# Logit-maximum phase: last chunk's scaling moved from ScalarE into VectorE's fold, an extra guard on the hot ring, and group bounds loaded ahead into registers

A Trainium2 kernel in raw Bass, reviewed for correctness before it was run.

## The reference

~~~python
import numpy as np
import jax
import jax.numpy as jnp
def _softmax(x, axis=-1):
    return jax.nn.softmax(x, axis=axis)
def _gelu(x):
    return jax.nn.gelu(x, approximate=True)
def _silu(x):
    return jax.nn.silu(x)
def _sigmoid(x):
    return jax.nn.sigmoid(x)
def _layernorm(x, axis=-1, eps=1e-05):
    m = jnp.mean(x, axis=axis, keepdims=True)
    v = jnp.var(x, axis=axis, keepdims=True)
    return (x - m) / jnp.sqrt(v + eps)
def _scatter_add(tgt, idx, src, axis=0):
    return tgt.at[idx].add(src)
def _segment_sum(src, seg, n):
    return jax.ops.segment_sum(src, seg, n)
kernel_name = 'mk_gnn_resnorm_d4_gnn_r16_a83871'
def setup_inputs(seed: int=0):
    np.random.seed(seed)
    _w = jnp.asarray
    def _rec_inputs():
        import jax
        import jax.numpy as jnp
        _gk = jax.random.key(seed)
        x = -0.0003713 + 1 * jax.random.normal(jax.random.fold_in(_gk, 1), (3125, 256), jnp.float32)
        src = jax.random.randint(jax.random.fold_in(_gk, 2), (100000,), 0, 3125, jnp.int32)
        dst = jnp.minimum((3125 * jax.random.uniform(jax.random.fold_in(_gk, 3), (100000,)) ** 2.0).astype(jnp.int32), 49999)
        _o = jnp.argsort(dst, stable=True)
        src = src[_o]
        dst = dst[_o]
        edge_attr_128 = -5.16925e-05 + 1.00005 * jax.random.normal(jax.random.fold_in(_gk, 12), (100000, 128), jnp.float32)
        edge_weight = jax.random.uniform(jax.random.fold_in(_gk, 14), (100000,), jnp.float32, 0.0, 0.999998)
        edge_weight_n2 = jax.random.uniform(jax.random.fold_in(_gk, 15), (100000,), jnp.float32, 0.0, 0.999998)
        return (x, src, dst, edge_attr_128, edge_weight, edge_weight_n2)
    x, src, dst, edge_attr_128, edge_weight, edge_weight_n2 = _rec_inputs()
    def _L0_gnn_setup():
        import jax, jax.numpy as jnp
        import numpy as np
        N = 3125
        E = 50000
        D = 256
        def gcn_conv(x, W, src, dst, n):
            h = x @ W
            ones = jnp.ones(src.shape[0], dtype=h.dtype)
            deg = jax.ops.segment_sum(ones, dst, num_segments=n)
            dinv = jnp.where(deg > 0, jax.lax.rsqrt(deg), 0.0)
            norm = dinv[src] * dinv[dst]
            msgs = h[src] * norm[:, None]
            return jax.ops.segment_sum(msgs, dst, num_segments=n)
        key = jax.random.key(seed)
        k1, k2, k3, k4 = jax.random.split(key, 4)
        x = jax.random.normal(k1, (N, D), dtype=jnp.float32)
        edge_index = jax.random.randint(k2, (2, E), 0, N, dtype=jnp.int64)
        scale = 1.0 / np.sqrt(D)
        W1 = jax.random.normal(k3, (D, D), dtype=jnp.float32) * scale
        W2 = jax.random.normal(k4, (D, D), dtype=jnp.float32) * scale
        return {'x': x, 'edge_index': edge_index, 'W1': W1, 'W2': W2}
    _L0_gnn_all = _L0_gnn_setup()
    _L0_gnn_in = {k: v for k, v in _L0_gnn_all.items() if k in ('W1', 'W2')}
    del _L0_gnn_all
    def _L1_gnn_setup():
        import jax, jax.numpy as jnp
        import numpy as np
        N_NODES = 3125
        N_EDGES = 50000
        IN_DIM = 256
        OUT_DIM = 256
        HEADS = 1
        EDGE_DIM = 128
        NEG_SLOPE = 0.01
        key = jax.random.key(seed)
        ks = jax.random.split(key, 8)
        x = jax.random.normal(ks[0], (N_NODES, IN_DIM), dtype=jnp.float32)
        edge_index = jax.random.randint(ks[1], (2, N_EDGES), 0, N_NODES, dtype=jnp.int64)
        edge_attr = jax.random.normal(ks[2], (N_EDGES, EDGE_DIM), dtype=jnp.float32)
        hc = HEADS * OUT_DIM
        Wn = jax.random.normal(ks[3], (hc, IN_DIM), dtype=jnp.float32) / np.sqrt(IN_DIM)
        bn = jnp.zeros((hc,), dtype=jnp.float32)
        We = jax.random.normal(ks[4], (hc, EDGE_DIM), dtype=jnp.float32) / np.sqrt(EDGE_DIM)
        be = jnp.zeros((hc,), dtype=jnp.float32)
        attn = jax.random.normal(ks[5], (1, HEADS, OUT_DIM), dtype=jnp.float32) * np.sqrt(2.0 / (HEADS * OUT_DIM + 1))
        return {'x': x, 'edge_index': edge_index, 'edge_attr': edge_attr, 'Wn': Wn, 'bn': bn, 'We': We, 'be': be, 'attn': attn}
    _L1_gnn_all = _L1_gnn_setup()
    _L1_gnn_in = {k: v for k, v in _L1_gnn_all.items() if k in ('Wn', 'bn', 'We', 'be', 'attn')}
    del _L1_gnn_all
    def _L2_gnn_setup():
        import jax, jax.numpy as jnp
        import numpy as np
        N_NODES = 6250
        N_EDGES = 50000
        DIM = 256
        EPS = 1e-05
        key = jax.random.key(seed)
        ks = jax.random.split(key, 12)
        H = DIM
        s = 1.0 / np.sqrt(H)
        s2 = 1.0 / np.sqrt(2 * H)
        return {'feat': jax.random.normal(ks[0], (N_NODES, DIM), dtype=jnp.float32), 'src': jax.random.randint(ks[1], (N_EDGES,), 0, N_NODES, dtype=jnp.int32), 'dst': jax.random.randint(ks[2], (N_EDGES,), 0, N_NODES, dtype=jnp.int32), 'iw': jax.random.uniform(ks[3], (N_EDGES,), dtype=jnp.float32), 'ow': jax.random.uniform(ks[4], (N_EDGES,), dtype=jnp.float32), 'gamma': jnp.ones((DIM,), jnp.float32), 'beta': jnp.zeros((DIM,), jnp.float32), 'W_in': jax.random.uniform(ks[5], (H, H), jnp.float32, -s, s), 'b_in': jax.random.uniform(ks[6], (H,), jnp.float32, -s, s), 'W_out': jax.random.uniform(ks[7], (H, H), jnp.float32, -s, s), 'b_out': jax.random.uniform(ks[8], (H,), jnp.float32, -s, s), 'W_x2i': jax.random.uniform(ks[9], (2 * H, 2 * H), jnp.float32, -s2, s2), 'b_x2i': jax.random.uniform(ks[10], (2 * H,), jnp.float32, -s2, s2), 'W_h2h': jax.random.uniform(ks[11], (H, 2 * H), jnp.float32, -s, s)}
    _L2_gnn_all = _L2_gnn_setup()
    _L2_gnn_in = {k: v for k, v in _L2_gnn_all.items() if k in ('gamma', 'beta', 'W_in', 'b_in', 'W_out', 'b_out', 'W_x2i', 'b_x2i', 'W_h2h')}
    del _L2_gnn_all
    def _L3_gnn_setup():
        import jax, jax.numpy as jnp
        import numpy as np
        N_NODES = 6250
        N_EDGES = 100000
        IN_DIM = 256
        HID0 = 128
        HID1 = 64
        def _glorot(key, shape):
            fan_in, fan_out = (shape[0], shape[1])
            lim = (6.0 / (fan_in + fan_out)) ** 0.5
            return jax.random.uniform(key, shape, jnp.float32, -lim, lim)
        def gcn_conv(x, edge_index, W, b):
            n = x.shape[0]
            loop = jnp.arange(n, dtype=edge_index.dtype)
            row = jnp.concatenate([edge_index[0], loop])
            col = jnp.concatenate([edge_index[1], loop])
            deg = jax.ops.segment_sum(jnp.ones_like(col, jnp.float32), col, num_segments=n)
            dis = jnp.where(deg > 0, jax.lax.rsqrt(jnp.maximum(deg, 1e-12)), 0.0)
            norm = dis[row] * dis[col]
            h = x @ W
            msg = h[row] * norm[:, None]
            out = jax.ops.segment_sum(msg, col, num_segments=n)
            return out + b
        key = jax.random.key(seed)
        ks = jax.random.split(key, 8)
        x = jax.random.normal(ks[0], (N_NODES, IN_DIM), jnp.float32)
        edge_index = jax.random.randint(ks[1], (2, N_EDGES), 0, N_NODES, jnp.int32)
        return {'x': x, 'edge_index': edge_index, 'W_conv': _glorot(ks[2], (IN_DIM, HID0)), 'b_conv': jnp.zeros((HID0,), jnp.float32), 'W_lin': _glorot(ks[3], (HID0, HID1)), 'b_lin': jnp.zeros((HID1,), jnp.float32), 'W_dec1': _glorot(ks[4], (HID1, HID0)), 'b_dec1': jnp.zeros((HID0,), jnp.float32), 'W_dec2': _glorot(ks[5], (HID0, IN_DIM)), 'b_dec2': jnp.zeros((IN_DIM,), jnp.float32)}
    _L3_gnn_all = _L3_gnn_setup()
    _L3_gnn_in = {k: v for k, v in _L3_gnn_all.items() if k in ('W_conv', 'b_conv', 'W_lin', 'b_lin', 'W_dec1', 'b_dec1', 'W_dec2', 'b_dec2')}
    del _L3_gnn_all
    return {'x': x, 'src': src, 'dst': dst, 'edge_attr_128': edge_attr_128, 'edge_weight': edge_weight, 'edge_weight_n2': edge_weight_n2, 'L0_gnn_W1': _L0_gnn_in['W1'], 'L0_gnn_W2': _L0_gnn_in['W2'], 'L1_gnn_Wn': _L1_gnn_in['Wn'], 'L1_gnn_bn': _L1_gnn_in['bn'], 'L1_gnn_We': _L1_gnn_in['We'], 'L1_gnn_be': _L1_gnn_in['be'], 'L1_gnn_attn': _L1_gnn_in['attn'], 'L2_gnn_gamma': _L2_gnn_in['gamma'], 'L2_gnn_beta': _L2_gnn_in['beta'], 'L2_gnn_W_in': _L2_gnn_in['W_in'], 'L2_gnn_b_in': _L2_gnn_in['b_in'], 'L2_gnn_W_out': _L2_gnn_in['W_out'], 'L2_gnn_b_out': _L2_gnn_in['b_out'], 'L2_gnn_W_x2i': _L2_gnn_in['W_x2i'], 'L2_gnn_b_x2i': _L2_gnn_in['b_x2i'], 'L2_gnn_W_h2h': _L2_gnn_in['W_h2h'], 'L3_gnn_W_conv': _L3_gnn_in['W_conv'], 'L3_gnn_b_conv': _L3_gnn_in['b_conv'], 'L3_gnn_W_lin': _L3_gnn_in['W_lin'], 'L3_gnn_b_lin': _L3_gnn_in['b_lin'], 'L3_gnn_W_dec1': _L3_gnn_in['W_dec1'], 'L3_gnn_b_dec1': _L3_gnn_in['b_dec1'], 'L3_gnn_W_dec2': _L3_gnn_in['W_dec2'], 'L3_gnn_b_dec2': _L3_gnn_in['b_dec2']}
def reference(x, src, dst, edge_attr_128, edge_weight, edge_weight_n2, L0_gnn_W1, L0_gnn_W2, L1_gnn_Wn, L1_gnn_bn, L1_gnn_We, L1_gnn_be, L1_gnn_attn, L2_gnn_gamma, L2_gnn_beta, L2_gnn_W_in, L2_gnn_b_in, L2_gnn_W_out, L2_gnn_b_out, L2_gnn_W_x2i, L2_gnn_b_x2i, L2_gnn_W_h2h, L3_gnn_W_conv, L3_gnn_b_conv, L3_gnn_W_lin, L3_gnn_b_lin, L3_gnn_W_dec1, L3_gnn_b_dec1, L3_gnn_W_dec2, L3_gnn_b_dec2):
    import jax
    import jax.numpy as jnp
    def _L0_gnn_ref(x, edge_index, W1, W2):
        import jax, jax.numpy as jnp
        import numpy as np
        N = 3125
        E = 50000
        D = 256
        def gcn_conv(x, W, src, dst, n):
            h = x @ W
            ones = jnp.ones(src.shape[0], dtype=h.dtype)
            deg = jax.ops.segment_sum(ones, dst, num_segments=n)
            dinv = jnp.where(deg > 0, jax.lax.rsqrt(deg), 0.0)
            norm = dinv[src] * dinv[dst]
            msgs = h[src] * norm[:, None]
            return jax.ops.segment_sum(msgs, dst, num_segments=n)
        n = x.shape[0]
        loops = jnp.arange(n, dtype=edge_index.dtype)
        src = jnp.concatenate([edge_index[0], loops])
        dst = jnp.concatenate([edge_index[1], loops])
        h = gcn_conv(x, W1, src, dst, n)
        h = jax.nn.relu(h)
        return gcn_conv(h, W2, src, dst, n)
    def _L1_gnn_ref(x, edge_index, edge_attr, Wn, bn, We, be, attn):
        import jax, jax.numpy as jnp
        import numpy as np
        N_NODES = 3125
        N_EDGES = 50000
        IN_DIM = 256
        OUT_DIM = 256
        HEADS = 1
        EDGE_DIM = 128
        NEG_SLOPE = 0.01
        N = x.shape[0]
        H, C = (attn.shape[1], attn.shape[2])
        src, dst = (edge_index[0], edge_index[1])
        h = x @ Wn.T + bn
        e = edge_attr @ We.T + be
        xj = h[src].reshape(-1, H, C)
        ee = e.reshape(-1, H, C)
        a = jax.nn.leaky_relu(jnp.sum((xj + ee) * attn, axis=-1), NEG_SLOPE)
        m = jax.ops.segment_max(a, dst, num_segments=N)
        a = jnp.exp(a - m[dst])
        denom = jax.ops.segment_sum(a, dst, num_segments=N)
        a = a / (denom[dst] + 1e-16)
        msg = (xj * a[..., None]).reshape(-1, H * C)
        out = jax.ops.segment_sum(msg, dst, num_segments=N)
        return jax.nn.relu(out)
    def _L2_gnn_ref(feat, src, dst, iw, ow, gamma, beta, W_in, b_in, W_out, b_out, W_x2i, b_x2i, W_h2h):
        import jax, jax.numpy as jnp
        import numpy as np
        N_NODES = 6250
        N_EDGES = 50000
        DIM = 256
        EPS = 1e-05
        N = feat.shape[0]
        num_steps = 1
        mean = jnp.mean(feat, axis=0)
        var = jnp.var(feat, axis=0)
        h = (feat - mean) * jax.lax.rsqrt(var + EPS) * gamma + beta
        for _ in range(num_steps):
            feat_in = h @ W_in + b_in
            feat_out = h @ W_out + b_out
            a_in = jax.ops.segment_sum(feat_in[src] * iw[:, None], dst, num_segments=N)
            a_out = jax.ops.segment_sum(feat_out[dst] * ow[:, None], src, num_segments=N)
            a = jnp.concatenate((a_in, a_out), axis=1)
            xi = a @ W_x2i + b_x2i
            hh = h @ W_h2h
            i_i, i_n = jnp.split(xi, 2, axis=1)
            h_i, h_n = jnp.split(hh, 2, axis=1)
            input_gate = jax.nn.sigmoid(i_i + h_i)
            new_gate = jnp.tanh(i_n + h_n)
            h = new_gate + input_gate * (h - new_gate)
        return h
    def _L3_gnn_ref(x, edge_index, W_conv, b_conv, W_lin, b_lin, W_dec1, b_dec1, W_dec2, b_dec2):
        import jax, jax.numpy as jnp
        import numpy as np
        N_NODES = 6250
        N_EDGES = 100000
        IN_DIM = 256
        HID0 = 128
        HID1 = 64
        def _glorot(key, shape):
            fan_in, fan_out = (shape[0], shape[1])
            lim = (6.0 / (fan_in + fan_out)) ** 0.5
            return jax.random.uniform(key, shape, jnp.float32, -lim, lim)
        def gcn_conv(x, edge_index, W, b):
            n = x.shape[0]
            loop = jnp.arange(n, dtype=edge_index.dtype)
            row = jnp.concatenate([edge_index[0], loop])
            col = jnp.concatenate([edge_index[1], loop])
            deg = jax.ops.segment_sum(jnp.ones_like(col, jnp.float32), col, num_segments=n)
            dis = jnp.where(deg > 0, jax.lax.rsqrt(jnp.maximum(deg, 1e-12)), 0.0)
            norm = dis[row] * dis[col]
            h = x @ W
            msg = h[row] * norm[:, None]
            out = jax.ops.segment_sum(msg, col, num_segments=n)
            return out + b
        h = gcn_conv(x, edge_index, W_conv, b_conv)
        h = jax.nn.relu(h)
        z = h @ W_lin + b_lin
        d = jax.nn.relu(z @ W_dec1 + b_dec1)
        out = d @ W_dec2 + b_dec2
        return out
    edge_index = jnp.stack([src, dst])
    x = _layernorm(x + _L0_gnn_ref(x, edge_index, L0_gnn_W1, L0_gnn_W2), axis=-1)
    x = _layernorm(x + _L1_gnn_ref(x, edge_index, edge_attr_128, L1_gnn_Wn, L1_gnn_bn, L1_gnn_We, L1_gnn_be, L1_gnn_attn), axis=-1)
    x = _layernorm(x + _L2_gnn_ref(x, src, dst, edge_weight, edge_weight_n2, L2_gnn_gamma, L2_gnn_beta, L2_gnn_W_in, L2_gnn_b_in, L2_gnn_W_out, L2_gnn_b_out, L2_gnn_W_x2i, L2_gnn_b_x2i, L2_gnn_W_h2h), axis=-1)
    x = _layernorm(x + _L3_gnn_ref(x, edge_index, L3_gnn_W_conv, L3_gnn_b_conv, L3_gnn_W_lin, L3_gnn_b_lin, L3_gnn_W_dec1, L3_gnn_b_dec1, L3_gnn_W_dec2, L3_gnn_b_dec2), axis=-1)
    return x
_drawn_inputs = setup_inputs
def setup_inputs(seed=0):
    import zlib
    import numpy as np
    out = dict(_drawn_inputs(seed))
    spreads = {'L1_gnn_bn': (0.0, 0.1),
     'L1_gnn_be': (0.0, 0.8),
     'L2_gnn_gamma': (1.0, 0.2),
     'L2_gnn_beta': (0.0, 0.1),
     'L3_gnn_b_conv': (0.0, 0.1),
     'L3_gnn_b_lin': (0.0, 0.1),
     'L3_gnn_b_dec1': (0.0, 0.1),
     'L3_gnn_b_dec2': (0.0, 0.1)}
    factors = {'L2_gnn_b_x2i': 7.795}
    for name, (base, spread) in spreads.items():
        noise = np.random.default_rng([zlib.crc32(name.encode()), seed]).standard_normal(out[name].shape)
        drawn = base * np.exp(spread * noise) if base else spread * noise
        out[name] = jnp.asarray(drawn.astype(out[name].dtype))
    for name, factor in factors.items():
        out[name] = (out[name] * factor).astype(out[name].dtype)
    return out
~~~

## The kernel before

This version passed the check below.

Parts that the change does not touch are left out, as marked.

~~~python
import concourse.bass as bass
from concourse import mybir
from contextlib import ExitStack
fp32 = mybir.dt.float32
bf16 = mybir.dt.bfloat16
i32 = mybir.dt.int32
fp32r = mybir.dt.float32r
ALU = mybir.AluOpType
ACT = mybir.ActivationFunctionType
AX = mybir.AxisListType
ds = bass.ds
N = 3125
E = 100000
D = 256
DE = 128
P = 125
NB = N // P
EC = E // P
L = 128
BUCKETS = NB * NB
HALF = NB // 5
G = 2 * HALF
RING = 4
PARTS = 5
W = G // PARTS
S = 128
NU = E // L + NB * HALF + 2 * NB
NG = -(-NU // 2)
NT = NG // RING + 1
NGA = (NT + 2) * RING
NUA = 2 * NGA
FILL, FILLS = 33, 8
NCA = HALF * (FILL * (-(-(NUA - FILL * FILLS) // FILL)) + FILL * FILLS)
NCW = -(-HALF * NUA // L) * L
F = 8
SRC, DST, WIN, WOUT, EDGE, PAIRS = range(6)
PW = P + 1
ONE = P + 1
VOID = -(1.0 + 49024.0 / 2 ** 23)
TS = 128
BIG = 1.0e30
MID = NUA // 2
UNROLL = 8
MAGIC = 12582912.0
EXACT = 4096
TOP = -4096
HEAVY = 32
assert E // (EXACT + 1) <= HEAVY
EPS = 1e-5
EVEN = (slice(0, 112), slice(112, P))
class Steps:
    def __init__(self, sems, unroll, amount=1, i0=0, head=0):
        self.sems, self.unroll, self.amount, self.i0, self.head = sems, unroll, amount, i0, head
    def begin(self, eng):
# ... lines 55 to 71 left out
    def freed(self, eng, i, j):
        eng.wait_ge(self.sem(j), self._count(i, j) * self.amount + self.head)
class Chain:
    def __init__(self, eng, sem, start=0):
        self.eng, self.sem, self.start, self.n = eng, sem, start, 0
    def wait(self):
# ... lines 78 to 83 left out
class Scope:
    def __init__(self, nc, ctx, tag):
        self.nc, self.ctx, self.tag = nc, ctx, tag
        self.sems = []
        self.regs = {}
    def sb(self, name, shape, dt=fp32):
        return self.ctx.enter_context(self.nc.sbuf_tensor(f"{self.tag}_{name}", shape, dt))
    def ps(self, name, shape, dt=fp32):
        return self.ctx.enter_context(self.nc.psum_tensor(f"{self.tag}_{name}", shape, dt))
    def sem(self, name):
        self.sems.append(self.ctx.enter_context(self.nc.semaphore(f"{self.tag}_{name}")))
        return self.sems[-1]
    def registers(self, eng, name):
        if (eng, name) not in self.regs:
            self.regs[eng, name] = [self.ctx.enter_context(eng.register(f"{self.tag}_{name}{n}")) for n in range(G)]
        return self.regs[eng, name]
    def steps(self, name, slots=2, unroll=5, amount=1, head=0):
        return Steps([self.sem(f"{name}{s}") for s in range(slots)], unroll, amount, head=head)
def clear_semaphores(nc, scope):
    with nc.Block() as block:
        @block.gpsimd
        def _(pool):
            numbers = sorted(sem.num for sem in scope.sems)
            first = [n for n in numbers if n - 1 not in numbers]
            last = [n for n in numbers if n + 1 not in numbers]
            for a, b in zip(first, last):
                pool.sem_clear(range(a, b + 1))
def load_rows(sp, rows, sem):
    for tile, vector in rows:
        sp.dma_start(tile[:, :], vector.partition_broadcast(P)).then_inc(sem, 16)
def group_range(eng, k, d):
    g0 = eng.value_load(k["group_start"][0:1, ds(d, 1)], min_val=0, max_val=NG - 1)
    g1 = eng.value_load(k["group_start"][0:1, ds(d + 1, 1)], min_val=1, max_val=NG)
    return g0, g1
def tiles_of(ps):
    return ps[0:P, 0:NB * TS].rearrange("p (s q) -> p s q", q=TS)
def turns_of(eng, k):
    return eng.value_load(k["group_start"][0:1, 30:31], min_val=1, max_val=NT)
def full_turns_of(eng, k):
    return eng.value_load(k["group_start"][0:1, 29:30], min_val=1, max_val=NT - 1)
def unit_turns_of(eng, k):
    return eng.value_load(k["group_start"][0:1, 28:29], min_val=1, max_val=NT)
class Offsets:
    def __init__(self, eng, s, name, table, most):
        self.eng, self.table, self.most = eng, table, most
        self.regs = s.registers(eng, name)[0:2]
    def load(self, g):
        self.eng.load(self.regs, self.table[0:1, ds(2 * g, 2)])
    def pair(self):
        return [self.eng.snap(r, min_val=0, max_val=self.most) for r in self.regs]
def zero_tiles(nc, k, ps, a=0, b=7):
    for q in range(a, b):
        nc.tensor.matmul(ps[:, 512 * q:512 * q + 1], k["zeros_bf"][:, 0:128], k["zeros_bf"][:, 0:1], start=True, stop=False,
                         skip_group_check=True)
class Ring:
    def __init__(self, s, parts):
        self.parts = parts
        self.buf = s.sb("ring", [L, RING, len(parts), G * S], bf16)
        self.landed = [s.sem(f"landed{r}") for r in range(RING)]
        self.arrived = s.sem("arrived")
        self.scope = s
    def on_sp(self, sp, k, read):
        hot = k["hot"]
        at = Offsets(sp, self.scope, "unit", k["unit_at"], NUA - 1)
        def load(j):
            for u, unit in enumerate(at.pair()):
                for n, part in enumerate(self.parts):
                    sp.dma_start(self.buf[:, j % RING, n, HALF * S * u:HALF * S * u + HALF * S],
                                 hot[part][ds(unit, 1), :, :].rearrange("o p n -> (o p) n")).then_inc(self.landed[j % RING], 16)
        n = 32 * len(self.parts)
        for j in range(RING - 1):
            at.load(j)
            load(j)
        sp.wait_ge(self.landed[0], n)
        sp.sem_inc(self.arrived, 1)
        with sp.Fori(0, full_turns_of(sp, k)) as i:
            for j in range(RING):
                g = RING * i + j
                sp.wait_ge(self.landed[(j + 1) % RING], n * (i + (j + 1) // RING) + n)
                sp.sem_inc(self.arrived, 1)
                at.load(g + RING - 1)
                for sem in read:
                    sp.wait_ge(sem, g + 1)
                load(j + RING - 1)
        full = full_turns_of(sp, k)
        for j in range(RING):
# ... lines 170 to 173 left out
            if j == 0:
                at.load(g + RING - 1)
                for sem in read:
                    sp.wait_ge(sem, g + 1)
                load(RING - 1)
        sp.sem_inc(self.arrived, 2)
    def part(self, g, n):
# ... lines 181 to 183 left out
C = 8
GP = E // (C * P)
def phase_count(nc, k, src, dst, w_in, w_out, we, be, attn, A, B, X):
    ctx = ExitStack()
    with ctx:
# ... lines 189 to 197 left out
        Q = EC // 5
# ... lines 199 to 214 left out
        split, moded, rowed, turned, blocks_out, fields_out = (
            a.sem(n) for n in ("split", "moded", "rowed", "turned", "blocks_out", "fields_out"))
        hot, counted, m5ed, summed, grouped, prefixed, mined, flipped, spread, vdone = (
            a.sem(n) for n in ("hot", "counted", "m5ed", "summed", "grouped", "prefixed", "mined", "flipped", "spread", "vdone"))
        planes = (dblkg, sblkg, dmodg, smodg, win, wout)
        stage = f["stage"]
        CONSTS = 12
        def by_node(t):
            return t.rearrange("g (p j) -> g j p", j=C)
        with nc.Block() as block:
            @block.sync
            def _(sp):
# ... lines 227 to 237 left out
                for q in range(FILLS):
                    sp.dma_start(k["slots"][:, q * w:(q + 1) * w, :], empty[:, :, :]
                                 ).then_inc(stored if q else padded, 16)
                for t, (plane, rows) in enumerate(((k["dblk_rows"], dbr), (k["sblk_rows"], sbr))):
                    sp.wait_ge(rowed, t + 1)
                    sp.dma_start(plane, rows[:, :]).then_inc(stored, 16)
                sp.wait_ge(stored, 9 * 16)
                sp.wait_ge(started, 1)
                fills = sp.value_load(k["group_start"][0:1, 31:32], min_val=1, max_val=NCA // w - FILLS)
                with sp.Fori(0, fills) as q:
                    sp.dma_start(k["slots"][:, ds((q + FILLS) * w, w), :], empty[:, :, :]).then_inc(padded, 16)
# ... lines 249 to 274 left out
            def _(dve):
# ... lines 276 to 295 left out
                for q in range(5):
# ... lines 297 to 300 left out
                    for b in range(NB):
                        ins = v.tensor_scalar(ohs[:, q % 2, b, :], sbf[:, Q * q:Q * q + Q], float(b), None, ALU.is_equal)
                    ins.then_inc(hot, 1)
                    if q == 0:
                        chain(v.tensor_reduce(least[:, :], dblkg, AX.X, ALU.min))
# ... lines 306 to 311 left out
                dve.wait_ge(flipped, 1)
                chain(v.tensor_reduce(f["last"][:, :], pF[0:NB, 0:GP], AX.X, ALU.max))
                chain(v.tensor_scalar(f["last"][:, :], f["last"][:, :], 1.0, 2.0, ALU.max, ALU.add))
                dve.wait_ge(vdone, 1)
                chain(v.tensor_copy(f["vrow"][:, :], pV[0:P, 0:DE]))
# ... lines 317 to 322 left out
                chain(v.tensor_scalar(nch[:, :], nch[:, :], MAGIC, None, ALU.add))
                chain(v.tensor_scalar(nch[:, :], nch[:, :], -MAGIC, 1.0, ALU.add, ALU.max))
                chain(v.tensor_reduce(most[:, :], nch[:, :].rearrange("d (f j) -> d f j", f=HALF), AX.X, ALU.max))
                chain(v.tensor_scalar(f["length"][:, :], f["iop"][0:NB, :], float(NB - 1), 1.0, ALU.is_ge, ALU.add))
                chain(v.tensor_tensor(most[:, HALF - 1:HALF], most[:, HALF - 1:HALF], f["length"][:, :], ALU.max))
                chain(v.tensor_reduce(f["length"][:, :], most[:, :], AX.X, ALU.add))
                grp, first, starts = f["grp"], f["first"], f["starts"]
                chain(v.tensor_scalar(units[:, 1:2], f["length"][:, :], 0.5, 0.5, ALU.add, ALU.mult))
                chain(v.tensor_scalar(units[:, 1:2], units[:, 1:2], MAGIC, None, ALU.add))
                v.tensor_scalar(grp[:, :], units[:, 1:2], -MAGIC, None, ALU.add).then_inc(grouped, 1)
                chain(v.tensor_tensor_scan(inc[:, :], one25[:, :], most[:, :], 0.0, ALU.mult, ALU.add))
                chain(v.tensor_tensor(first[:, :], inc[:, :], most[:, :], ALU.subtract))
                dve.wait_ge(prefixed, 1)
                chain(v.tensor_copy(k["group_start"][0:1, 0:NB + 1], pK[0:1, 128:128 + NB + 1]))
# ... lines 337 to 373 left out
            def _(pe):
                t_ = nc.tensor
                pe.wait_ge(consts, CONSTS)
                for t, plane in enumerate(planes):
# ... lines 378 to 383 left out
                    if t >= 2:
                        pe.wait_ge(blocks_out if t < 4 else fields_out, t % 2 + 1)
                    for j in range(C):
                        ins = t_.transpose(pT[0:P, 8 * (t % 2) + j, 0:GP], by_node(plane)[:, j, :], k["ident"][0:GP, 0:GP])
# ... lines 388 to 396 left out
                for q in range(5):
                    pe.wait_ge(hot, q + 1)
                    if q == 0:
                        t_.matmul(pM[0:P, 0:P], k["zeros_bf"][0:P, 0:P], k["zeros_bf"][0:P, 0:P], start=True, stop=False,
# ... lines 401 to 410 left out
                ins.then_inc(summed, 1)
                pe.wait_ge(grouped, 1)
                t_.matmul(pK[0:1, 128:128 + NB + 1], f["grp"][:, :], ptri[:, 0:NB + 1], start=True, stop=True)
                t_.matmul(pK[0:NB, 256:257], ptri[:, 0:NB], f["grp"][:, :], start=True, stop=True)
# ... lines 415 to 417 left out
SLOT, KINDS = 4, 3
def phase_front(nc, k, edge_attr, A, X, x, w1):
    ctx = ExitStack()
    with ctx:
# ... lines 422 to 427 left out
        K = 2 * NB + 3
        CP = C * P
# ... lines 430 to 443 left out
        T = b.sb("T", [L, 2, KINDS * HALF, P])
# ... lines 445 to 473 left out
        AHEAD = 2
        HEAD = 8
        TURNS = GP // 4
        def blocks(eng, step):
            def bound(b):
                return eng.value_load(k["block_start"][0:1, ds(b, 1)], min_val=0, max_val=NU)
            def some(i, n):
# ... lines 481 to 488 left out
        with nc.Block() as block:
# ... lines 490 to 538 left out
            def _(dve):
# ... lines 540 to 575 left out
                def place(chain, i, u):
# ... lines 577 to 585 left out
                    v.scalar_tensor_tensor(index[:, ds(g * C, 2 * C)], spot[:, :], float(NCA), chk[:, :], ALU.mult, ALU.add
                                           ).then_inc(placed, 2)
                def turn(chain, i, first, last):
                    for u in range(4):
                        row_hots(i, u)
# ... lines 591 to 624 left out
                PER = 4 + 2 * 6
# ... lines 626 to 715 left out
            def _(act):
# ... lines 717 to 733 left out
                def put_logit(i, u):
# ... lines 735 to 740 left out
                    nc.scalar.activation(stage[:, ds(g * C, C), EDGE], dot[:, u, :], ACT.Identity, bias=f["becol"][:, :]
                                         ).then_inc(staged, 1)
                def turn(i, first):
                    for u in range(4):
                        high(i, u)
# ... lines 746 to 762 left out
                def widen(u):
# ... lines 764 to 766 left out
                    nc.scalar.copy(left_in[:, :, :].rearrange("p c n -> p (c n)"),
                                   hot[:, ds(u % SLOT, 1), SRC, :].rearrange("p a n -> p (a n)")).then_inc(cast, 1)
                    nc.scalar.copy(k["words"][:, ds(act.snap(word_at[0], min_val=0, max_val=NCW - HALF), HALF), :],
                                   words_in[:, ds(u % UNROLL, 1), :, :].rearrange("p a c (t f) -> p (a c) t f", f=4)[:, :, :, 0]
# ... lines 771 to 810 left out
            def _(pe):
# ... lines 812 to 837 left out
                def look(i, u):
# ... lines 839 to 841 left out
                    for t in range(2):
# ... lines 843 to 846 left out
                        ins.then_inc(looked, 1)
                def turn(i, first, last):
                    for u in range(4):
                        carry(i, u)
                        if not (last and u == 3):
                            count(i + (u + 1) // 4, (u + 1) % 4)
                        negate(i, u)
                        if not (first and u == 0):
                            look(i - (u == 0), (u - 1) % 4)
                for sem in (counted, negated, looked):
# ... lines 857 to 880 left out
                def step(b, n, i, u0, u1, following):
# ... lines 882 to 886 left out
                    with pe.Fori(u0, u1) as u:
                        pe.wait_ge(hots, u + 1)
                        for c in range(HALF):
                            src, dst = (hot[:, ds(u % SLOT, 1), t, c * S:c * S + w].rearrange("p a n -> p (a n)") for t, w in ((SRC, S), (DST, ONE + 1)))
                            ins = t_.matmul(tile(0, c, ONE + 1), src, dst, start=False, stop=False, skip_group_check=True)
                        ins.then_inc(counted_in, 1)
# ... lines 893 to 975 left out
def phase_logits(nc, k, logit, negated, scratch):
    ctx = ExitStack()
    with ctx:
        s = Scope(nc, ctx, "lm")
        hot, planes = s.sb("hot", [L, RING, G * S], bf16), s.sb("planes", [L, RING, G * L], bf16)
        node = s.sb("node", [L, 2, G * L], bf16)
        raised, top, tops = s.sb("raised", [L, 2, G * P]), s.sb("top", [L, G // 2 * P]), negated
        pairs = s.sb("pairs", [L, G // 2 * P])
        v3, rest, z = s.sb("v3", [P, NB, 3], bf16), s.sb("rest", [P, NB]), s.sb("z", [L, G])
        least, low, floor, ones = s.sb("least", [L, 2]), s.sb("low", [1, 4]), s.sb("floor", [L, 1]), s.sb("ones", [P, L])
        greatest, diag = s.sb("greatest", [P, NB]), scratch[:, :, 0:P]
        BLOCKS, BANKS = NCW // L, 4
        WRITES = -(-BLOCKS // BANKS)
# ... lines 989 to 996 left out
        split, chain_sem, sloped = s.sem("split"), s.sem("chain"), s.sem("sloped")
        expanded, looked, summed, ready, lifted, grouped, topped = (
            s.sem(n) for n in ("expanded", "looked", "summed", "ready", "lifted", "grouped", "topped"))
        joined, passed, turned, ended = (s.sem(n) for n in ("joined", "passed", "turned", "ended"))
        PZ = 4
        with nc.Block() as block:
            @block.sync
            def _(sp):
# ... lines 1005 to 1008 left out
                def load_hot(g, j):
                    unit_at.load(g)
                    for t, unit in enumerate(unit_at.pair()):
                        sp.dma_start(hot[:, j % RING, HALF * S * t:HALF * S * t + HALF * S],
                                     k["hot"][DST][ds(unit, 1), :, :].rearrange("o p n -> (o p) n")).then_inc(hot_landed[j % RING], 16)
                for b in range(BLOCKS):
                    if b % BANKS == BANKS - 1 or b == BLOCKS - 1:
                        b0 = b // BANKS * BANKS
                        sp.wait_ge(copied, b + 1)
                        sp.dma_start(k["src_rows"][b0 * L:(b + 1) * L, :].rearrange("(b c) l -> c b l", c=L), rows[:, b0:b + 1, :]
                                     ).then_inc(written, 16)
                load_hot(0, 0)
                sp.wait_ge(written, 16 * WRITES)
                for j in range(3):
                    load_planes(j, j)
                sp.wait_ge(landed[0], 16)
                sp.sem_inc(arrived, 1)
                def turn(i, last):
                    for j in range(RING):
                        g = RING * i + j
                        sp.wait_ge(expanded, g + 2)
                        sp.sem_inc(passed, 1)
                        load_planes(g + 3, j + 3)
                        sp.wait_ge(landed[(j + 1) % RING], 16 * (i + (j + 1) // RING) + 16)
                        sp.sem_inc(arrived, 1)
                        sp.wait_ge(lifted, g + 1)
                        sp.sem_inc(passed, 1)
                        if not last or j < 3:
                            load_hot(g + 1, j + 1)
                        sp.wait_ge(hot_landed[j], 32 * i + 32)
                        sp.sem_inc(hot_arrived, 1)
                turns = full_turns_of(sp, k)
                with sp.Fori(0, turns) as i:
                    turn(i, False)
                turns = full_turns_of(sp, k)
                turn(turns, True)
                for j in range(1, 3):
                    sp.wait_ge(landed[j], 16 * turns + 32)
                    sp.sem_inc(arrived, 1)
            @block.vector
            def _(dve):
                v = nc.vector
                def expand(g):
                    dve.wait_ge(arrived, g + 1)
                    dve.wait_ge(looked, g + 1)
                    v.tensor_scalar(node[:, ds(g % 2, 1), :].rearrange("p a n -> p (a n)"),
                                    planes[:, ds(g % RING, 1), :].rearrange("p a n -> p (a n)"), iop[:, :], None, ALU.is_equal
                                    ).then_inc(expanded, 1)
                def total(chain, g, between=lambda: None):
                    dve.wait_ge(looked, g + 3)
                    ins = v.tensor_reduce(z[:, :], ps[:, ds((g % PZ) * 512, 3 * G)].rearrange("p (c t) -> p c t", t=3), AX.X, ALU.add)
                    ins.then_inc(chain_sem, 1)
                    between()
                    chain.wait()
                    dve.sem_inc(summed, 1)
                    at = logit[:, ds(G * g, G)]
                    v.scalar_tensor_tensor(at, z[:, :], floor[:, :], at, ALU.subtract, ALU.add).then_inc(ready, 1)
                def slope(t, parts):
                    chain(v.tensor_scalar(t, t, floor[0:parts, :], None, ALU.add))
                    chain(v.scalar_tensor_tensor(t, t, 0.01, t, ALU.mult, ALU.max))
                def halve(d, g, first):
                    lift = raised[:, ds(g % 2, 1), :].rearrange("p a n -> p (a n)")
                    dve.wait_ge(lifted, g + 4)
                    dve.wait_ge(joined, d + 1) if first else dve.wait_ge(topped, g + 1)
                    v.tensor_tensor((top if first else pairs)[:, :], lift[:, 0:G // 2 * P], lift[:, G // 2 * P:G * P], ALU.max
                                    ).then_inc(grouped, 1)
                    if first:
                        dve.sem_inc(topped, 1)
                def greater(g):
                    dve.wait_ge(grouped, g + 3)
                    v.tensor_tensor(top[:, :], top[:, :], pairs[:, :], ALU.max).then_inc(topped, 1)
                chain = Chain(dve, chain_sem)
                chain(v.memset(least[:, :], 3.0e38))
                chain(v.tensor_reduce(least[0:P, 0:1], k["hs"][:, :], AX.X, ALU.min))
                v.tensor_reduce(least[:, 1:2], k["words"][:, :, 1], AX.X, ALU.min).then_inc(bounded, 1)
                values = k["hs"][:, :]
                chain(v.tensor_copy(v3[:, :, 0], values))
                chain(v.tensor_tensor(rest[:, :], values, v3[:, :, 0], ALU.subtract))
                chain(v.tensor_copy(v3[:, :, 1], rest[:, :]))
                chain(v.tensor_tensor(rest[:, :], rest[:, :], v3[:, :, 1], ALU.subtract))
                v.tensor_copy(v3[:, :, 2], rest[:, :]).then_inc(split, 1)
                dve.wait_ge(gathered, 1)
                chain(v.tensor_reduce(low[:, 0:2], bank(7)[0:1, 0:2 * L].rearrange("p (t l) -> p t l", t=2), AX.X, ALU.min))
                v.tensor_tensor(low[:, 2:3], low[:, 0:1], low[:, 1:2], ALU.add).then_inc(bounded, 1)
                dve.wait_ge(gathered, 2)
                chain(v.tensor_copy(floor[:, :], bank(7)[:, 256:257]))
                for sem, head in ((summed, PZ), (grouped, 2), (joined, 1), (expanded, 2), (topped, 1)):
                    dve.sem_inc(sem, head)
                expand(0)
                expand(1)
                total(chain, 0)
                expand(2)
                dve.wait_ge(ready, 1)
                total(chain, 1)
                n = chain.n
                dve.sem_inc(passed, 1)
                def step(d, g, first):
                    chain = Chain(dve, chain_sem, n + g)
                    halve(d, g, first)
                    expand(g + 3)
                    dve.wait_ge(ready, g + 2)
                    total(chain, g + 2, (lambda: None) if first else (lambda: greater(g)))
                    assert chain.n == 1
                with dve.Fori(0, NB) as d:
                    g0, g1 = group_range(dve, k, d)
                    step(d, g0, True)
                    with dve.Fori(g0 + 1, g1) as g:
                        step(d, g, False)
                    dve.wait_ge(grouped, g1 + 2)
                    dve.wait_ge(topped, g1 + 1)
                    v.tensor_reduce(tops[:, ds(d, 1), :].rearrange("p a n -> p (a n)"),
                                    top[:, :].rearrange("p (c n) -> p n c", n=P), AX.X, ALU.max).then_inc(joined, 1)
                g0, g1 = group_range(dve, k, NB - 1)
                with dve.Fori(g1, turns_of(dve, k) * RING) as g:
                    dve.wait_ge(looked, g + 4)
                    dve.sem_inc(expanded, 1)
                    dve.wait_ge(looked, g + 5)
                    dve.sem_inc(summed, 1)
                    dve.sem_inc(ready, 1)
                    dve.wait_ge(lifted, g + 4)
                    dve.sem_inc(grouped, 1)
                turns = turns_of(dve, k)
                dve.wait_ge(lifted, turns * RING + 3)
                dve.wait_ge(ready, turns * RING + 2)
                chain = Chain(dve, sloped)
                slope(logit, L)
                dve.wait_ge(turned, 1)
                v.tensor_reduce(greatest[:, :], ps[0:P, 0:NB * L].rearrange("p (b l) -> p b l", l=L), AX.X, ALU.max).then_inc(ended, 1)
                dve.wait_ge(ended, 1)
                slope(greatest[:, :], P)
                for b in range(NB):
                    ins = v.tensor_scalar(diag[:, b, :], k["ident"][0:P, 0:P], greatest[:, b:b + 1], -1.0, ALU.mult, ALU.mult)
                ins.then_inc(ended, 1)
                dve.wait_ge(turned, 2)
                v.tensor_copy(negated, ps[:, 0:NB * L].rearrange("p (b l) -> p b l", l=L)[:, :, 0:P]).then_inc(ended, 1)
                dve.wait_ge(ended, 3)
            @block.scalar
            def _(act):
                for b in range(BLOCKS):
                    act.wait_ge(flipped, b + 1)
                    nc.scalar.copy(rows[:, b, :], bank(b % BANKS)[:, 0:L]).then_inc(copied, 1)
                act.sem_inc(lifted, 3)
                with act.Fori(0, turns_of(act, k)) as i:
                    for j in range(RING):
                        g = RING * i + j
                        act.wait_ge(ready, g + 1)
                        act.wait_ge(hot_arrived, g + 1)
                        act.wait_ge(grouped, g + 1)
                        for c in range(G):
                            ins = nc.scalar.activation(raised[:, j % 2, c * P:(c + 1) * P], hot[:, j, c * S:c * S + P], ACT.Copy,
                                                       scale=logit[:, ds(G * g + c, 1)])
                        ins.then_inc(lifted, 1)
            @block.gpsimd
            def _(pool):
                nc.gpsimd.memset(ones[:, :], 1.0).then_inc(cleared, 1)
            @block.tensor
            def _(pe):
                t_ = nc.tensor
                for b in range(BLOCKS):
                    if b >= BANKS:
                        pe.wait_ge(copied, b - BANKS + 1)
                    t_.transpose(bank(b % BANKS)[:, 0:L], k["words"][:, b * L:(b + 1) * L, 0], k["ident"][:, :]).then_inc(flipped, 1)
                pe.wait_ge(bounded, 1)
                for t in range(2):
                    ins = t_.transpose(bank(7)[0:1, L * t:L * t + L], least[:, t:t + 1], k["ident"][:, :])
                ins.then_inc(gathered, 1)
                pe.wait_ge(cleared, 1)
                pe.wait_ge(bounded, 2)
                t_.matmul(bank(7)[:, 256:257], ones[0:1, :], low[:, 2:3], start=True, stop=True).then_inc(gathered, 1)
                pe.wait_ge(split, 1)
                pe.wait_ge(copied, BLOCKS)
                at = Offsets(pe, s, "at", k["block_at"], HALF * (HALF - 1))
                pe.sem_inc(looked, 2)
                def look(g, j):
                    units = at.pair()
                    pe.wait_ge(expanded, g + 3)
                    pe.wait_ge(summed, g + 1)
                    for c in range(G):
                        if c == G // 2:
                            at.load(g + 1)
                        ins = t_.matmul(bank(j % PZ)[0:L, 3 * c:3 * c + 3], node[0:P, j % 2, L * c:L * c + L],
                                        v3[:, ds(units[c // HALF], HALF), :][:, c % HALF, :],
                                        start=True, stop=True)
                    ins.then_inc(looked, 1)
                at.load(0)
                with pe.Fori(0, turns_of(pe, k)) as i:
                    for j in range(RING):
# ... lines 1196 to 1209 left out
        clear_semaphores(nc, s)
class Count:
    def __init__(self, scope, name, head=0):
        self.sem, self.head = scope.sem(name), head
    def begin(self, eng):
# ... lines 1215 to 1226 left out
class RowNorm:
    CHAINED = 5
    def __init__(self, s):
        self.stats, self.mv = s.sb("stats", [P, 2, 6]), s.sb("mv", [P, 2, 2])
        self.ve, self.sd, self.rs = s.sb("ve", [P, 2]), s.sb("sd", [P, 2]), s.sb("rs", [P, 2])
        self.shifted, self.rooted = Count(s, "shifted"), Count(s, "rooted")
        self.passed = s.sem("passed")
    def on_dve(self, nc, dve, chain, d, h, r, y):
        v = nc.vector
        chain(v.bn_stats(self.stats[:, h, :], r))
        dve.sem_inc(self.passed, 1)
        chain(v.bn_aggr(self.mv[:, h, :], self.stats[:, h, :]))
        chain(v.tensor_scalar(self.ve[:, h:h + 1], self.mv[:, h, 1:2], EPS, None, ALU.add))
# ... lines 1240 to 1246 left out
def phase_project(nc, k, X, A):
    KC = D // 128
# ... lines 1249 to 1297 left out
PIECES = 5
PB = NB // PIECES
LOOK, HELD = 7, 3
JOINT, BANKS = 3, 4
TURN, MULTIPLY = 3, 0
class Linear:
    KC = D // 128
    def __init__(self, nc, s, k, x, rowed, weights, rows, chained, finish, out):
        self.out = out
        self.nc, self.k, self.x, self.rowed, self.weights, self.chained, self.finish = nc, k, x, rowed, weights, chained, finish
# ... lines 1308 to 1314 left out
        self.turned, self.copied, self.multiplied, self.finished = (
            Count(s, n, 2) for n in ("turned", "copied", "multiplied", "finished"))
    def load(self, sp):
        sp.dma_start(self.w[:, :, :], self.weights.rearrange("(t c) n -> c t n", c=128)).then_inc(self.ready, 16)
        load_rows(sp, self.rows.values(), self.ready)
# ... lines 1320 to 1353 left out
def phase_conv(nc, k, tag, H, width, chained, make_row, make_tail, following=None):
    ctx = ExitStack()
    with ctx:
        s = Scope(nc, ctx, tag)
        T = s.sb("T", [L, LOOK, PB * P])
# ... lines 1359 to 1381 left out
        with nc.Block() as block:
# ... lines 1383 to 1468 left out
            def _(dve):
                v = nc.vector
                def step(d, h, n):
# ... lines 1472 to 1480 left out
                    dve.sem_inc(rowed.sem, 1)
                def top(b):
                    if b >= 2:
                        dve.wait_ge(raised, b - 1)
# ... lines 1485 to 1511 left out
SET, SLOTS = 4, 7
def phase_decode(nc, k, H, X, scratch, a, out):
    ctx = ExitStack()
    with ctx:
# ... lines 1516 to 1518 left out
        WIDE = PB * P
        T = s.sb("T", [L, SLOTS, SET, WIDE + 1])
# ... lines 1521 to 1547 left out
        with nc.Block() as block:
            @block.sync
            def _(sp):
                def load(i, q):
                    n, group = PIECES * i + q, sets[i]
                    if n >= SLOTS:
# ... lines 1554 to 1650 left out
            def _(dve):
# ... lines 1652 to 1684 left out
                for q in range(PIECES):
# ... lines 1686 to 1689 left out
                    chain(v.tensor_tensor(top[:, q % 2, :, :], H[:, part, 0:H0], keep, ALU.mult))
                    v.tensor_tensor(halves[:, part, H0:2 * H0], top[:, q % 2, :, :], halves[:, part, 0:H0], ALU.subtract).then_inc(split, 1)
                dve.wait_ge(split, PIECES)
                dve.wait_ge(ready, 16 * 7)
# ... lines 1694 to 1720 left out
def phase_weighted(nc, k, tag, by_dst, H, width, weight, make, attention=None, scratch=None):
    ctx = ExitStack()
    with ctx:
# ... lines 1724 to 1727 left out
        T = [scratch[:, :, h * P:h * P + P] for h in range(2)]
# ... lines 1729 to 1743 left out
        def blocks(eng, step):
            for d in range(3):
                step(d, d % 2, min(d, 2))
            with eng.Fori(0, (NB - 3) // 2) as i:
                for j in range(2):
                    step(2 * i + 3 + j, (j + 1) % 2, 2)
        def tiles_full(eng, g1):
            for f in range(PARTS):
                used.freed(eng, g1, f)
# ... lines 1753 to 1906 left out
def phase_attended(nc, k, H, X, scratch, attention):
    PER = 9
# ... lines 1909 to 1946 left out
def phase_streams(nc, k, X, A, B, a_in, a_out, t, a):
    KC = D // 128
    ctx = ExitStack()
    with ctx:
        s = Scope(nc, ctx, "gio")
        jobs = [(by_dst, out, range(d, min(d + SET, NB))) for by_dst, out in ((True, a_in), (False, a_out)) for d in range(0, NB, SET)]
        WIDE = PB * P
        HELD = 5
        T = s.sb("T", [L, HELD, SET * WIDE])
# ... lines 1956 to 1979 left out
        VAR, FUSE = 3, 1
# ... lines 1981 to 1984 left out
        with nc.Block() as block:
            @block.sync
            def _(sp):
                def load(i, q):
                    by_dst, out, group = jobs[i]
                    n = PIECES * i + q
# ... lines 1991 to 2090 left out
            def _(act):
# ... lines 2092 to 2104 left out
                for q in range(HALF):
                    for o in range(2):
                        act.dma_start(rows5[NB * q:NB * q + NB, o, :, :].rearrange("p t n -> p (t n)"),
                                       k["pair"][:, o, ONE, q * WIDE:(q + 1) * WIDE]).then_inc(tallies_in, 16)
                act.dma_start(t["w"][:, 2 * KC:3 * KC, :], a["L2_gnn_W_h2h"].rearrange("(t c) n -> c t n", c=128)).then_inc(late_in, 16)
                act.dma_start(t["wc"][:, :, :], a["L3_gnn_W_conv"].rearrange("(t c) n -> c t n", c=128)).then_inc(late_in, 16)
# ... lines 2111 to 2184 left out
def phase_gates(nc, k, X, a_in, a_out, Hn, t, out):
    KC = D // 128
    ctx = ExitStack()
    with ctx:
# ... lines 2189 to 2191 left out
        BIASES = 4
# ... lines 2193 to 2340 left out
def build_program(nc, a, out):
    ctx = ExitStack()
    with ctx:
        s = Scope(nc, ctx, "all")
        def dram(name, shape):
            return nc.dram_tensor(name, shape, fp32).ap()
        X, A, B = s.sb("X", [P, NB, D]), s.sb("A", [P, NB, D + 1]), s.sb("B", [P, NB, D])
        columns = (lambda q: A[:, :, :].rearrange("p b n -> p (b n)")[:, EC * q:EC * q + EC])
        k = {
# ... lines 2350 to 2359 left out
            "hot": [nc.dram_tensor(f"hot{t}", [NUA, L, HALF * S], bf16).ap() for t in (SRC, DST)], "slots": dram("slots", [L, NCA, F]),
            "dblk_rows": nc.dram_tensor("dblk_rows", [GP, C * P], bf16).ap(),
            "sblk_rows": nc.dram_tensor("sblk_rows", [GP, C * P], bf16).ap(),
            "src_rows": nc.dram_tensor("src_rows", [NCW, L], bf16).ap(), "iop": s.sb("iop", [128, 1]),
# ... lines 2364 to 2429 left out
_INS = ['x', 'src', 'dst', 'edge_attr_128', 'edge_weight', 'edge_weight_n2', 'L0_gnn_W1', 'L0_gnn_W2', 'L1_gnn_Wn',
# ... lines 2431 to 2433 left out
def kernel(**inputs):
# ... lines 2435 to 2440 left out
    for name in _INS:
# ... lines 2442 to 2446 left out
        args[name] = nc.dram_tensor(f"in_{name}_dram", a.shape, _mybir.dt.from_np(a.dtype), kind="ExternalInput").ap()
    out = nc.dram_tensor("out_0_dram", (N, D), _mybir.dt.float32, kind="ExternalOutput").ap()
# ... lines 2449 to 2452 left out
~~~

## The change

In `phase_logits`, ScalarE scales ten one-hot chunks per group by their logits and VectorE folds them in pairs with a maximum. The change takes the tenth chunk off ScalarE. VectorE now multiplies `hot` by the logit column and takes the maximum with chunk 4 in one `scalar_tensor_tensor`, and SP also waits for that read before it refills a `hot` slot. A new `Bounds` class loads each block's first and past-end group into two VectorE registers at the end of the previous block, in place of two loads at the head of each block.

~~~diff
--- before.py
+++ after.py
@@ -130,8 +130,17 @@
     def load(self, g):
         self.eng.load(self.regs, self.table[0:1, ds(2 * g, 2)])
     def pair(self):
         return [self.eng.snap(r, min_val=0, max_val=self.most) for r in self.regs]
+class Bounds:
+    def __init__(self, eng, nc, s, k, name):
+        self.eng, self.nc, self.table = eng, nc, k["group_start"]
+        self.regs = s.registers(eng, name)[0:2]
+    def load(self, d):
+        self.eng.load(self.regs, self.table[0:1, ds(d, 2)])
+    def pair(self):
+        first, past = (self.eng.snap(r) for r in self.regs)
+        return self.nc.s_assert_within(first, 0, NG - 1), self.nc.s_assert_within(past, 1, NG)
 def zero_tiles(nc, k, ps, a=0, b=7):
     for q in range(a, b):
         nc.tensor.matmul(ps[:, 512 * q:512 * q + 1], k["zeros_bf"][:, 0:128], k["zeros_bf"][:, 0:1], start=True, stop=False,
                          skip_group_check=True)
@@ -1032,8 +1041,10 @@
                         sp.wait_ge(landed[(j + 1) % RING], 16 * (i + (j + 1) // RING) + 16)
                         sp.sem_inc(arrived, 1)
                         sp.wait_ge(lifted, g + 1)
                         sp.sem_inc(passed, 1)
+                        sp.wait_ge(grouped, g + 1)
+                        sp.sem_inc(passed, 1)
                         if not last or j < 3:
                             load_hot(g + 1, j + 1)
                         sp.wait_ge(hot_landed[j], 32 * i + 32)
                         sp.sem_inc(hot_arrived, 1)
@@ -1069,10 +1080,14 @@
                 def halve(d, g, first):
                     lift = raised[:, ds(g % 2, 1), :].rearrange("p a n -> p (a n)")
                     dve.wait_ge(lifted, g + 4)
                     dve.wait_ge(joined, d + 1) if first else dve.wait_ge(topped, g + 1)
-                    v.tensor_tensor((top if first else pairs)[:, :], lift[:, 0:G // 2 * P], lift[:, G // 2 * P:G * P], ALU.max
-                                    ).then_inc(grouped, 1)
+                    into, q = (top if first else pairs)[:, :], G // 2 - 1
+                    v.tensor_tensor(into[:, 0:q * P], lift[:, 0:q * P], lift[:, (q + 1) * P:(G - 1) * P], ALU.max)
+                    v.scalar_tensor_tensor(into[:, q * P:q * P + P],
+                                           hot[:, ds(g % RING, 1), :].rearrange("p a n -> p (a n)")[:, (G - 1) * S:(G - 1) * S + P],
+                                           logit[:, ds(G * g + G - 1, 1)], lift[:, q * P:q * P + P], ALU.mult, ALU.max
+                                           ).then_inc(grouped, 1)
                     if first:
                         dve.sem_inc(topped, 1)
                 def greater(g):
                     dve.wait_ge(grouped, g + 3)
@@ -1108,17 +1123,20 @@
                     expand(g + 3)
                     dve.wait_ge(ready, g + 2)
                     total(chain, g + 2, (lambda: None) if first else (lambda: greater(g)))
                     assert chain.n == 1
+                bounds = Bounds(dve, nc, s, k, "bound")
+                bounds.load(0)
                 with dve.Fori(0, NB) as d:
-                    g0, g1 = group_range(dve, k, d)
+                    g0, g1 = bounds.pair()
                     step(d, g0, True)
                     with dve.Fori(g0 + 1, g1) as g:
                         step(d, g, False)
                     dve.wait_ge(grouped, g1 + 2)
                     dve.wait_ge(topped, g1 + 1)
                     v.tensor_reduce(tops[:, ds(d, 1), :].rearrange("p a n -> p (a n)"),
                                     top[:, :].rearrange("p (c n) -> p n c", n=P), AX.X, ALU.max).then_inc(joined, 1)
+                    bounds.load(d + 1)
                 g0, g1 = group_range(dve, k, NB - 1)
                 with dve.Fori(g1, turns_of(dve, k) * RING) as g:
                     dve.wait_ge(looked, g + 4)
                     dve.sem_inc(expanded, 1)
@@ -1153,9 +1171,9 @@
                         g = RING * i + j
                         act.wait_ge(ready, g + 1)
                         act.wait_ge(hot_arrived, g + 1)
                         act.wait_ge(grouped, g + 1)
-                        for c in range(G):
+                        for c in range(G - 1):
                             ins = nc.scalar.activation(raised[:, j % 2, c * P:(c + 1) * P], hot[:, j, c * S:c * S + P], ACT.Copy,
                                                        scale=logit[:, ds(G * g + c, 1)])
                         ins.then_inc(lifted, 1)
             @block.gpsimd
~~~

## The check

The check is the build for the chip, then a run in the instruction-level simulator with its race detector on. The run must end, and the outputs must be finite and agree with the reference within bounds. The ways it can end:

A. it passes
B. a data race: two accesses to the same memory (SBUF, PSUM or DRAM) that nothing orders, a PSUM bank conflict among them
C. a semaphore race: a wait that different increments can meet, or an increment or clear that is not ordered with a wait and can change what the wait sees
D. deadlock or hang: instructions wait on each other for ever, whether the build finds the cycle, the simulator stops, or the run times out
E. NaN or inf turns up in an output or on the way
F. wrong values: finite, but they differ from the reference by more than the check allows
G. a read of memory that was never written or still holds another tile's data, or an access out of bounds
H. the build refuses the kernel: no space, an operand or instruction that the hardware rules do not allow, or a check of the builder such as low-precision accumulation
I. the chip stops the program with an error

## The review, before the run

**The `hot` ring (highest risk).** VectorE is a new reader of `hot[:, g % RING]`.
- `load_hot(g + 1, j + 1)` overwrites the slot of group g-3.
- `grouped` has head 2 and gains one per group, so `halve(m)` brings it to m+3.
- Releasing group g-3 needs `grouped >= g`. The new `sp.wait_ge(grouped, g + 1)` asks for `halve(g-2)`, which is one group stricter and so safe.
- The increment sits on the second instruction, the one that reads `hot`, so it also covers the first `tensor_tensor` on the same in-order engine.
- ScalarE's read is still covered by `lifted >= g + 1`.

**Arrival of `hot` for VectorE.** `halve(g)` waits `lifted >= g + 4`. With head 3, that is ScalarE's group g, which had waited `hot_arrived >= g + 1`. SP posts that only after `hot_landed[j]` reaches `32 * i + 32`. The chain is complete.

**Does the stricter wait deadlock?**
- At SP's trip g, `hot_arrived` is already g and `arrived` is g+2.
- `halve(g-2)` needs ScalarE's group g-2, which needs `hot_arrived >= g-1`, `ready >= g-1` (`total(g-2)`) and `grouped >= g-1` (`halve(g-4)`). All are reachable.
- The `expand(g)` before it needs `arrived >= g+1`, which is met.
- ScalarE's own wait for group g is already `grouped >= g + 1`, so SP adds no stronger dependency.
- Trips 0 and 1 pass on the head of 2. Trip 2 needs `halve(0)`, with `hot_arrived` at 2.
- In the padding loop, `grouped` still gains one per group. Trip T-1 needs the increment of T-3, which needs look T-1 and ScalarE's group T-3; neither depends on that SP wait.

**`grouped` as a semaphore.** Only VectorE increments it. Before the padding's sequencer increments, `dve.wait_ge(grouped, g1 + 2)` drains the engine's increments. No visible wait uses `passed`.

**The `logit` column on VectorE.** `total(g)` writes it with `ready`. Step g-1 waits `ready >= g + 1` before `halve(g)`; for g = 0 there is `dve.wait_ge(ready, 1)`. Later totals write other columns, and `slope` comes after all folds.

**`top`, `pairs` and `raised`.**
- The two writes cover columns 0:500 and 500:625, with no overlap.
- `greater` waits `grouped >= g + 3`, after both.
- `raised` columns 1125:1250 are no longer written. The fold reads 0:500, 625:1125 and 500:625 only.
- ScalarE's reuse of `raised` is still guarded by `grouped >= g + 1`.

**Index and numerics.** Chunk 9 is `hot` columns 1152:1277 with `logit` column 10g+9, exactly what ScalarE used. Multiplication by a one-hot in fp32 and a maximum give the same values. in0 is bf16 and in1 fp32; `tensor_tensor` in this phase already mixes the two. All operands start at partition 0. Three register-held addresses, one of them the pointer scalar, are new on VectorE here, though ScalarE already uses a register-held scale.

**`Bounds`.**
- The pair is snapped at the head of the body, and every use of `g0` and `g1` precedes `bounds.load(d + 1)`, so the reload cannot spoil them.
- The code after the loop takes fresh values from `group_range`.
- `s.registers` names ten registers for two in use.

**Least trusted place.** At d = 24, `bounds.load(25)` reads `group_start` columns 25 and 26. The visible copy writes only `0:NB + 1`, columns 0 to 25, and the other visible uses are columns 28 to 31. Column 26 may never have been written. It is inside the table, since column 31 exists. The value lands in a register that is never snapped, asserted or used. As an integer register load of filler bits it should do no harm, unless the simulator refuses the read itself.

Chances: A 0.73, B 0.04, C 0.02, D 0.03, E 0.01, F 0.02, G 0.07, H 0.07, I 0.01.

Forecast: A.

## The result

The version read memory that it had not written, or went out of bounds.

~~~text
RuntimeError: Attempt to read data for sbuf tensor all_group_start (id: 14) accessed memory that's partially uninitialized
~~~

## The repair

A later version passed the same check. Against the failing version:

~~~diff
--- before.py
+++ after.py
@@ -129,22 +129,21 @@
         self.regs = s.registers(eng, name)[0:2]
     def load(self, g):
         self.eng.load(self.regs, self.table[0:1, ds(2 * g, 2)])
     def pair(self):
         return [self.eng.snap(r, min_val=0, max_val=self.most) for r in self.regs]
 class Bounds:
     def __init__(self, eng, nc, s, k, name):
         self.eng, self.nc, self.table = eng, nc, k["group_start"]
         self.regs = s.registers(eng, name)[0:2]
-    def load(self, d):
+    def at(self, d):
         self.eng.load(self.regs, self.table[0:1, ds(d, 2)])
-    def pair(self):
-        first, past = (self.eng.snap(r) for r in self.regs)
+        first, past = (self.eng.snap(r, donate=True) for r in self.regs)
         return self.nc.s_assert_within(first, 0, NG - 1), self.nc.s_assert_within(past, 1, NG)
 def zero_tiles(nc, k, ps, a=0, b=7):
     for q in range(a, b):
         nc.tensor.matmul(ps[:, 512 * q:512 * q + 1], k["zeros_bf"][:, 0:128], k["zeros_bf"][:, 0:1], start=True, stop=False,
                          skip_group_check=True)
 class Ring:
     def __init__(self, s, parts):
         self.parts = parts
         self.buf = s.sb("ring", [L, RING, len(parts), G * S], bf16)
@@ -1119,29 +1118,27 @@
                 dve.sem_inc(passed, 1)
                 def step(d, g, first):
                     chain = Chain(dve, chain_sem, n + g)
                     halve(d, g, first)
                     expand(g + 3)
                     dve.wait_ge(ready, g + 2)
                     total(chain, g + 2, (lambda: None) if first else (lambda: greater(g)))
                     assert chain.n == 1
                 bounds = Bounds(dve, nc, s, k, "bound")
-                bounds.load(0)
                 with dve.Fori(0, NB) as d:
-                    g0, g1 = bounds.pair()
+                    g0, g1 = bounds.at(d)
                     step(d, g0, True)
                     with dve.Fori(g0 + 1, g1) as g:
                         step(d, g, False)
                     dve.wait_ge(grouped, g1 + 2)
                     dve.wait_ge(topped, g1 + 1)
                     v.tensor_reduce(tops[:, ds(d, 1), :].rearrange("p a n -> p (a n)"),
                                     top[:, :].rearrange("p (c n) -> p n c", n=P), AX.X, ALU.max).then_inc(joined, 1)
-                    bounds.load(d + 1)
                 g0, g1 = group_range(dve, k, NB - 1)
                 with dve.Fori(g1, turns_of(dve, k) * RING) as g:
                     dve.wait_ge(looked, g + 4)
                     dve.sem_inc(expanded, 1)
                     dve.wait_ge(looked, g + 5)
                     dve.sem_inc(summed, 1)
                     dve.sem_inc(ready, 1)
                     dve.wait_ge(lifted, g + 4)
                     dve.sem_inc(grouped, 1)
~~~

## Which parts matter

Each of these was run through the same check:

- only the part of the repair at lines 1138 to 1138 (from `bounds.load(d + 1)`) of the failing version: failed with a data race ("RaceCondition: Single-core race (core 0) / READ(lm_raised) without proper synchronization with prior op WRITE(lm_raised) which is Activation instruction #2830, but this READ is only synchronized with Activation instructions through #2829. / Prior Instruction I-14393 : ACT Activation out=[dt.float32@lm_raised_set:[[2500, 128], [1, 125]]] in=[dt.bfloat16@lm_hot_set+2560:[[5120, 128], [1, 125]], 0, dt.float32@srt_words_set:R[Activation_tmp_14391][[9984, 128], [2, 1]], 0] func=ActivationFunctionType.Copy ")

## Why

**The fault.** The `Bounds` class moved the load of a block's bounds to the end of the block before it. The last statement in the body of `with dve.Fori(0, NB) as d:` is `bounds.load(d + 1)`, and it runs on every trip, the last included. The load takes two neighbouring columns: `self.eng.load(self.regs, self.table[0:1, ds(d, 2)])`.

**The arithmetic.** `NB` is `N // P` = 3125 // 125 = 25, so `d` runs from 0 to 24. The load before the loop, `bounds.load(0)`, reads columns 0 and 1. The loads at the end of the trips start at column `d + 1`, that is 1 to 25, and the last one reads columns 25 and 26.

The shown write of the prefix is `k["group_start"][0:1, 0:NB + 1]`, which fills columns 0 to 25. The other shown uses are columns 28 to 31. Column 25 is therefore written, and no shown line writes column 26. That fits the message: a read of `all_group_start` that is "partially uninitialized". It is not out of bounds, because column 31 exists.

In this loop the earlier version did not ask for column 26. There `group_range(dve, k, d)` read columns `d` and `d + 1`, at most 24 and 25. The values fetched by the last load were never used: no trip follows to call `bounds.pair()`, and the code after the loop takes its bounds from `group_range`. The simulator objected to the read itself.

**What the repair does.** It merges load and snap into `at(d)`, called at the head of the trip as `g0, g1 = bounds.at(d)`. The loads then start at columns 0 to 24 and end at 25 at most. Three lines belong together:
- deleting `bounds.load(d + 1)` removes the bad read;
- loading inside `at(d)` gives each block its own bounds;
- deleting `bounds.load(0)` only drops a load that has become redundant.

This is a cure: no address past the written columns is formed any more. The price is that the load is no longer ahead of the block that needs it.

**The run of one part.** With only `bounds.load(d + 1)` deleted, the registers keep block 0's bounds for all 25 blocks. From `d` = 1 on, `halve` then waits on an old group number through `dve.wait_ge(lifted, g + 4)`. That count was already reached in block 0, so the wait no longer orders VectorE behind ScalarE's current writes.

The message shows this race: a read of `lm_raised` against Activation #2830, a write of chunk 0, where the read is ordered only through #2829. Its input offset of 2560 is ring slot 2 (2 × 1280), so it wrote half 0 of `raised`. The deletion alone thus exchanges one fault for another; each block's bounds still have to be loaded somewhere. This run may have stopped before block 24, so it does not by itself show the first fault gone. The full repair's pass does.

**What has nothing to do with it.** The new `scalar_tensor_tensor` in `halve`, the ScalarE loop cut to `range(G - 1)`, and SP's extra wait on `grouped` are unchanged by the repair, and the repaired version passed with them. `donate=True` has no visible part in the failure, but it was not run apart.

**Not settled.** Lines that prepare `group_start` are left out, so that nothing writes column 26 is inferred from the message and the repair. The trip on which the partial version raced depends on block 0's group count, which is not shown. Keeping the early load but skipping it on the last trip, or writing column 26 beforehand, should also answer the message (not run).

## On a chip

By the code, no wrong result should follow on a chip: column 26 lies inside the table, and the loaded value goes to a register that is not used again before the phase ends its use of `Bounds`. This rests on the code alone; no skill page speaks of loading a register from unwritten SBUF.

## The review in hindsight

The review found the cause and chose another letter. Under its least trusted place it worked out that "At d = 24, `bounds.load(25)` reads `group_start` columns 25 and 26", and that the visible copy writes only columns 0 to 25. That is the read that the message and the repair point to.

The step that went wrong is the next one: "As an integer register load of filler bits it should do no harm, unless the simulator refuses the read itself." It judged the read by whether its value is used and gave G only 0.07. A check on written memory looks at the access, so a dead value does not excuse it.

The passing earlier version gave no comfort either: its `group_range(dve, k, d)` stopped at column 25, so nothing shown had ever needed column 26. With no line shown that fills that column, the suspicion stayed open and should have carried the forecast.

The runs contradict nothing else in it. The guards on `hot`, `raised`, `top` and `logit` that it traced are unchanged in the repaired version, which passed.

## What to carry to other kernels

When a load moves from the head of a trip to the end of the trip before it, work out the address on the last trip: it reaches one step past what the old loop read. Compare that address with the range that was written, not only with the size of the tensor. A fetched value that nobody uses still counts as a read for the checker. Dropping such a load without putting another in its place leaves stale loop bounds, and waits computed from stale bounds can be met already, so that they no longer order the current accesses.
